# A change to a kernel

A Trainium2 kernel in raw Bass. Each change is traced through the code before it is run; then its result is given, and at the end why.

## The inputs

From the reference program:

~~~python
kernel_name = 'mk_metaformer_d1_conv_nchw256_0f2dba'
_drawn_inputs = setup_inputs
def setup_inputs(seed: int = 0):
    np.random.seed(seed)
    _w = jnp.asarray
    def _rec_inputs():
        import jax
        import jax.numpy as jnp
        _gk = jax.random.key(seed)
        x = -0.0009896 + 1 * jax.random.normal(jax.random.fold_in(_gk, 1), (2, 256, 56, 56), jnp.float32)
        return x
    x = _rec_inputs()
    def _L0_conv_setup():
        import jax, jax.numpy as jnp
        import numpy as np
        K = 7
        NH = 8
        def _window_start(L, k):
            i = jnp.arange(L)
            return jnp.clip(i - k // 2, 0, L - k)
        key = jax.random.key(seed)
        ks = jax.random.split(key, 5)
        B, C, H, W = (2, 256, 56, 56)
        return {'x': jax.random.normal(ks[0], (B, C, H, W), dtype=jnp.float32), 'w_qkv': jax.random.normal(ks[1], (3 * C, C), dtype=jnp.float32) * 0.02, 'b_qkv': jnp.zeros((3 * C,), dtype=jnp.float32), 'rpb': jax.random.normal(ks[2], (NH, 2 * K - 1, 2 * K - 1), dtype=jnp.float32) * 0.02, 'w_proj': jax.random.normal(ks[3], (C, C), dtype=jnp.float32) * 0.02, 'b_proj': jnp.zeros((C,), dtype=jnp.float32)}
    _L0_conv_all = _L0_conv_setup()
    _L0_conv_in = {k: v for k, v in _L0_conv_all.items() if k in ('w_qkv', 'b_qkv', 'rpb', 'w_proj', 'b_proj', )}
    del _L0_conv_all
    def _L0_ffn_setup():
        import jax, jax.numpy as jnp
        import numpy as np
        TOP_K = 2
        key = jax.random.key(seed)
        ks = jax.random.split(key, 4)
        B, L, D, H, E = (8, 4096, 256, 1024, 8)
        s = 0.02
        return {'x': jax.random.normal(ks[0], (B, L, D), jnp.float32), 'Wg': jax.random.normal(ks[1], (D, E), jnp.float32) * s, 'bg': jnp.zeros((E,), jnp.float32), 'W1': jax.random.normal(ks[2], (E, D, H), jnp.float32) * s, 'b1': jnp.zeros((E, H), jnp.float32), 'W2': jax.random.normal(ks[3], (E, H, D), jnp.float32) * s, 'b2': jnp.zeros((E, D), jnp.float32)}
    _L0_ffn_all = _L0_ffn_setup()
    _L0_ffn_in = {k: v for k, v in _L0_ffn_all.items() if k in ('Wg', 'bg', 'W1', 'b1', 'W2', 'b2', )}
    del _L0_ffn_all
    return {
        "x": x,
        "L0_conv_w_qkv": _L0_conv_in["w_qkv"],
        "L0_conv_b_qkv": _L0_conv_in["b_qkv"],
        "L0_conv_rpb": _L0_conv_in["rpb"],
        "L0_conv_w_proj": _L0_conv_in["w_proj"],
        "L0_conv_b_proj": _L0_conv_in["b_proj"],
        "L0_ffn_Wg": _L0_ffn_in["Wg"],
        "L0_ffn_bg": _L0_ffn_in["bg"],
        "L0_ffn_W1": _L0_ffn_in["W1"],
        "L0_ffn_b1": _L0_ffn_in["b1"],
        "L0_ffn_W2": _L0_ffn_in["W2"],
        "L0_ffn_b2": _L0_ffn_in["b2"],
    }
def setup_inputs(seed=0):
    import zlib
    import numpy as np
    out = dict(_drawn_inputs(seed))
    spreads = {'L0_conv_b_qkv': (0.0, 0.1),
     'L0_conv_b_proj': (0.0, 0.1),
     'L0_ffn_bg': (0.0, 0.1),
     'L0_ffn_b1': (0.0, 0.307),
     'L0_ffn_b2': (0.0, 0.1)}
    factors = {'L0_conv_w_qkv': 3.096, 'L0_conv_rpb': 28.237}
    for name, (base, spread) in spreads.items():
        noise = np.random.default_rng([zlib.crc32(name.encode()), seed]).standard_normal(out[name].shape)
        drawn = base * np.exp(spread * noise) if base else spread * noise
        out[name] = jnp.asarray(drawn.astype(out[name].dtype))
    for name, factor in factors.items():
        out[name] = (out[name] * factor).astype(out[name].dtype)
    return out
~~~

## The kernel

This version passes the check below. Parts that the changes do not touch are left out, as marked.

~~~python
import math
import concourse.bass as bass
from concourse import mybir
from contextlib import ExitStack
F32 = mybir.dt.float32
F16 = mybir.dt.float16
BF16 = mybir.dt.bfloat16
I32 = mybir.dt.int32
U32 = mybir.dt.uint32
ALU = mybir.AluOpType
ACT = mybir.ActivationFunctionType
AX = mybir.AxisListType
B, C, H, W = 2, 256, 56, 56
# ... lines 14 to 19 left out
QT = 112
# ... lines 21 to 24 left out
KEYS = KR * KCOL
BANDS = H // QR
COLS = W // QC
BAND = QR * W
GROUPS = TOKENS // BAND
TPG = BAND // QT
# ... lines 31 to 38 left out
E, FH = 8, 1024
HC = FH // 128
ST = 256
CHOICES = 2 * TOKENS
HT = ST // 2
NT = ((CHOICES + E * (HT - 1)) // HT + 1) // 2
PAIRS = E // 2
PAIR0 = NT - PAIRS - 3
# ... lines 47 to 49 left out
TAIL = C
ROW = TAIL + 1 + 2 * E
# ... lines 52 to 54 left out
WSCALE = 64.0
# ... lines 56 to 62 left out
def attention_tiles(nc, c):
    def sb(name, shape, dt):
        return c.enter_context(nc.sbuf_tensor("h_" + name, shape, dt))
    def sem(name):
        return c.enter_context(nc.semaphore("h_" + name))
# ... lines 68 to 83 left out
def k_part(src, s, r0, h):
    return src[:, 2 + h, bass.ds(s * H * W + r0 * W, KR * W)].rearrange("(h d) n -> d h n", d=HD)
def q_part(src, s, r, h):
    return src[:, h, bass.ds(s * H * W + r * BAND, BAND)].rearrange("(h d) n -> d h n", d=HD)
# ... lines 88 to 103 left out
def load_values(queue, ht, v_rows, s, t, r0):
    grid = v_rows.rearrange("(b h w) c -> b h w c", b=B, h=H)
    for j in range(2):
        queue.dma_start(ht["v"][:, t, j, :], grid[s, bass.ds(r0 + j * KC_ROWS, KC_ROWS), key_col(t):key_col(t) + KCOL, :]
                        ).then_inc(ht["v_in"][t], 16)
def stage_a(nc, x, wqkv, bqk, brow, rpb, w1, ident, rpb_pad, rpb_cols, qk_hi, qk_lo, v_rows, bias, w1s, ht, q_mask, k_mask,
            ident16, bproj, op):
    with ExitStack() as c:
        def sb(name, shape, dt):
            return c.enter_context(nc.sbuf_tensor(name, shape, dt))
        def sem(name):
            return c.enter_context(nc.semaphore(name))
# ... lines 116 to 125 left out
        xg = sb("a_x", [QT, 2, TPG, C], F32)
# ... lines 127 to 138 left out
        ps_q = c.enter_context(nc.psum_tensor("a_ps_q", [128, 4, 512], F32))
# ... lines 140 to 177 left out
        def w1_part(n, e, s):
            return w1s[:, bass.ds(e, 1), n, s * WCH:(s + 1) * WCH].rearrange("p a n -> p (a n)")
        with nc.Block() as block:
            @block.sync
            def _(sp):
                def load(s, tok):
                    sp.dma_start(xg[:, s], x[bass.ds(tok, BAND), :].rearrange("(t p) c -> p t c", p=QT)
                                 ).then_inc(x_in[s], 16)
                def load_w1(s, e):
                    sp.dma_start(w1_in[:, s], w1[:, bass.ds(e, 1), s * WCH:(s + 1) * WCH
                                                 ].rearrange("p a n -> p (a n)")).then_inc(w1_ld[s], 16)
                def step(s, tok, e, more):
# ... lines 190 to 196 left out
                    sp.dma_start(qk_hi[:, :, bass.ds(tok, BAND)], o_hi[:, s]).then_inc(stored_hi[s], 16)
                    sp.dma_start(qk_lo[:, :, bass.ds(tok, BAND)], o_lo[:, s]).then_inc(stored_lo[s], 16)
                    sp.wait_ge(v_out, s + 1)
                    sp.dma_start(v_rows[bass.ds(tok, BAND), :].rearrange("(t p) c -> p t c", p=QT),
# ... lines 201 to 232 left out
            def _(dve):
# ... lines 234 to 238 left out
                def normalise(s):
                    dve.wait_ge(x_in[s], 16)
                    dve.sem_inc(x_in[s], -16)
                    for t in range(TPG):
                        last = dve.bn_stats(st6[:, s, t, :], xg[:, s, t, :])
# ... lines 244 to 248 left out
                def scale(s):
# ... lines 250 to 254 left out
                    for t in range(TPG):
                        last = dve.tensor_scalar(xn[:, s, t, :], xg[:, s, t, :], st2[:, s, t, 0:1], rs[:, s, t:t + 1],
                                                 ALU.subtract, ALU.mult)
# ... lines 258 to 262 left out
                def step(s, ahead, last):
# ... lines 264 to 267 left out
                    for m in range(4):
# ... lines 269 to 271 left out
                        else:
                            low = dve.scalar_tensor_tensor(kept(o_lo, s, m), chunk(ps_q, m), b_qk[:, m:m + 1],
                                                           kept(o_hi, s, m), ALU.add, ALU.subtract)
# ... lines 275 to 293 left out
                def bias_rows():
                    link(dve.tensor_scalar(b_f[:, 0:C], b_f[:, 0:C], HD ** -0.5, None, ALU.mult), 1)
# ... lines 296 to 308 left out
                dve.tensor_scalar(w_f[:, :, 0:C], w_f[:, :, 0:C], HD ** -0.5, None, ALU.mult).then_inc(scaled, 1)
# ... lines 310 to 343 left out
            def _(act):
# ... lines 345 to 355 left out
                def w1_high(s, e):
                    act.wait_ge(w1_ld[s], 16)
                    act.sem_inc(w1_ld[s], -16)
                    act.activation(w1_part(0, e, s), w1_in[:, s], ACT.Copy, scale=WSCALE)
                def w1_scaled(s):
                    act.activation(w1_in[:, s], w1_in[:, s], ACT.Copy, scale=WSCALE).then_inc(w1_hi, 1)
# ... lines 362 to 447 left out
            def _(pe):
# ... lines 449 to 458 left out
                def step(s, last):
                    pe.wait_ge(xt_ok, 1)
                    pe.sem_inc(xt_ok, -1)
                    for m in range(4):
                        if m < 2:
                            pe.matmul(ps_q[:, m, 0:BAND], b_rows[:, m * 128:(m + 1) * 128], even[:, :], start=True, stop=False)
                        for n in range(3 * KC):
                            (w, xx), k = parts[n % 3], n // 3
                            mm = pe.matmul(ps_q[:, m, 0:BAND], w[:, k, m * 128:(m + 1) * 128], xx[:, s, k, :],
                                           start=n == 0 and m >= 2, stop=n == 3 * KC - 1)
                        mm.then_inc(q_ok, 1)
# ... lines 470 to 473 left out
                    for t in range(TPG):
                        out = ps_v[0:QT, t // 2, (t % 2) * C:(t % 2 + 1) * C]
                        pe.matmul(out, even[:, 0:QT], b_rows[:, C:2 * C], start=True, stop=False)
                        for n in range(3 * KC):
                            (w, xx), k = parts[n % 3], n // 3
                            mm = pe.matmul(out, xx[:, s, k, t * QT:(t + 1) * QT], w[:, k, 2 * C:3 * C],
                                           start=False, stop=n == 3 * KC - 1)
                        if t % 2:
                            mm.then_inc(v_ok, 1)
# ... lines 483 to 490 left out
def projection_rows(nc, c):
    def sb(name, shape, dt):
        return c.enter_context(nc.sbuf_tensor("p_" + name, shape, dt))
    return {
# ... lines 495 to 499 left out
        "b_ld": c.enter_context(nc.semaphore("p_b_ld")), "b_step": c.enter_context(nc.semaphore("p_b_step")),
    }
def opening(nc, c):
    def sb(name, shape, dt):
        return c.enter_context(nc.sbuf_tensor("o_" + name, shape, dt, side="right"))
    def sem(name):
        return c.enter_context(nc.semaphore("o_" + name))
# ... lines 507 to 525 left out
def stage_b(nc, qk_hi, qk_lo, v_rows, bias, q_mask, k_mask, ident16, attn, x, wproj, wg, bg, ident, consts, tri,
            tok_no, tile_consts, op, ht):
    with ExitStack() as c:
        def sb(name, shape, dt):
            return c.enter_context(nc.sbuf_tensor(name, shape, dt))
        def sem(name):
            return c.enter_context(nc.semaphore(name))
# ... lines 533 to 544 left out
        ps_s = c.enter_context(nc.psum_tensor("b_ps_s", [128, 4, 512], F32))
# ... lines 546 to 575 left out
        def store_half(queue, r, n, h):
            s, t = n // COLS, n % COLS
            queue.dma_start(tiles[s, bass.ds(r * COLS + t, 1), :, h * 128:(h + 1) * 128].rearrange("a q c -> (a q) c"),
# ... lines 579 to 581 left out
        with nc.Block() as block:
# ... lines 583 to 636 left out
            def _(pe):
# ... lines 638 to 641 left out
                def scores(j, opens):
# ... lines 643 to 648 left out
                    for u in range(2):
                        hp = 2 * (j % SPT) + u
                        for rows, q, k in ((128, q_st1, k_st1), (96, q_st2, k_st2)):
                            mm = pe.matmul(ps_s[:, j % 4, u * KEYS:(u + 1) * KEYS],
# ... lines 653 to 656 left out
                    mm.then_inc(s_ok, 1)
# ... lines 658 to 711 left out
            def _(dve):
                dve.wait_ge(clear, 1)
                def bias_and_max(j, u, off):
# ... lines 715 to 717 left out
                    dve.tensor_tensor_reduce(
                        out=s_sb[:, j % RING, u * KEYS:(u + 1) * KEYS].rearrange("p (r w) -> p r w", w=KCOL),
                        in0=ps_s[:, j % 4, u * KEYS:(u + 1) * KEYS].rearrange("p (r w) -> p r w", w=KCOL),
                        in1=bias[:, hp, y:y + KR, xx:xx + KCOL], scale=-1.0, scalar=3.0e38, op0=ALU.add, op1=ALU.min,
# ... lines 722 to 724 left out
                def pair(off, first, last):
# ... lines 726 to 738 left out
                    def normalise(n):
# ... lines 740 to 742 left out
                        for h in range(2):
                            lanes = slice(h * TQ, (h + 1) * TQ)
                            done = dve.tensor_tensor(
                                o_sb[lanes, n % COLS], heads(n)[lanes, :, h * HD:(h + 1) * HD],
                                inv[lanes, n % 2, :].rearrange("p (a b) -> p a b", b=1).to_broadcast([TQ, HP, HD]),
                                ALU.mult)
# ... lines 749 to 839 left out
def stage_c(nc, x, attn, w2, b1, b2, ident16, x1_out, slots_dram, spare, carry, w2s, keep, op):
    with ExitStack() as c:
        def sb(name, shape, dt):
            return c.enter_context(nc.sbuf_tensor(name, shape, dt))
        def sem(name):
            return c.enter_context(nc.semaphore(name))
# ... lines 846 to 869 left out
        past = sb("c_past", [1, NT, E], F32)
        move = sb("c_move", [1, NT, E], F32)
        start = sb("c_start", [1, NT], F32)
        pad_no = sb("c_pad_no", [1, E], I32)
        expert_f = sb("c_expert_f", [1, NT], F32)
# ... lines 875 to 884 left out
        tile_no = tc[0:1, E + 1:E + 1 + NT]
        full_at = tc[0:1, E + 1 + NT:E + 1 + NT + MAXT]
# ... lines 887 to 925 left out
        with nc.Block() as block:
            @block.sync
            def _(sp):
# ... lines 929 to 963 left out
                for e in range(E // 2):
                    row = sp.value_load(pad_no[0:1, e:e + 1], min_val=0, max_val=ROWS - ST)
                    sp.dma_start(slots_dram[bass.ds(row, ST), :], spare).then_inc(pad_in, 16)
# ... lines 967 to 1037 left out
            def _(act):
# ... lines 1039 to 1064 left out
                def high_w2(p):
                    act.wait_ge(w2_ld[p % 2], 16 * (p // 2 + 1))
                    act.activation(w2_part(0, p), w_in[:, p % 2], ACT.Copy, scale=WSCALE).then_inc(w2_hi, 1)
# ... lines 1068 to 1080 left out
                for e in range(E // 2, E):
                    row = act.value_load(pad_no[0:1, e:e + 1], min_val=0, max_val=ROWS - ST)
                    act.dma_start(slots_dram[bass.ds(row, ST), :], spare).then_inc(pad_in, 16)
            @block.gpsimd
            def _(pool):
                def send(i):
# ... lines 1087 to 1089 left out
                    for b in range(2 * groups(i)):
                        pool.indirect_dma_start(out=slots_dram, out_offset=bass.IndirectOffsetOnAxis(
                            ap=slot[:, s, b:b + 1], axis=0), in_=xs[:, s, b // 2, :], in_offset=None).then_inc(sent[s], 16)
# ... lines 1093 to 1097 left out
            def _(dve):
# ... lines 1099 to 1103 left out
                def residual(i):
# ... lines 1105 to 1110 left out
                    if n == GPS:
                        dve.tensor_tensor(x1[:, s].rearrange("p (b g) c -> p b (g c)", b=2), ps_p[:, :, :],
                                          x_sb[:, s].rearrange("p (b g) c -> p b (g c)", b=2), ALU.add).then_inc(add_ok, 1)
                    else:
                        dve.tensor_tensor(x1[:, s, 0:n, :].rearrange("p g c -> p (g c)"), ps_p[:, 0, 0:n * C],
                                          x_sb[:, s, 0:n, :].rearrange("p g c -> p (g c)"), ALU.add).then_inc(add_ok, 1)
# ... lines 1117 to 1123 left out
                def scales(i):
# ... lines 1125 to 1127 left out
                    dve.scalar_tensor_tensor(shift[:, s, 0:n], st2[:, s, 0:n, 0], -1.0, rs[:, s, 0:n], ALU.mult, ALU.mult
                                             ).then_inc(ab_ok, 1)
                def choose(i):
# ... lines 1131 to 1137 left out
                    lg, top = xs_f[:, r, 0:n, TAIL + 1:TAIL + 1 + E], xs_f[:, r, 0:n, TAIL + 1 + E:ROW]
                    if n < GPS:
                        dve.memset(hot[:, s, 2 * n, :], 0.0)
                    link(dve.tensor_tensor(lg, ps_g[:, 0:n * E].rearrange("p (g e) -> p g e", g=n),
                                           b_g[:, :].rearrange("p (a e) -> p a e", a=1).to_broadcast([128, n, E]), ALU.add))
# ... lines 1143 to 1152 left out
                def place(i):
                    r, s, n = i % XS_RING, i % 2, 2 * groups(i)
                    dve.wait_ge(rank_ok, i + 1)
                    dve.tensor_tensor(pos[:, 0:n, :], ps_r[:, 0:n * E].rearrange("p (b e) -> p b e", e=E),
                                      carry[:, :].rearrange("p (a e) -> p a e", a=1).to_broadcast([128, n, E]), ALU.add)
                    link(dve.tensor_copy(xs[:, r, 0:n // 2, TAIL], tok_sb[:, begin(i):begin(i + 1)]))
                    dve.tensor_tensor(carry[:, :], ps_r[:, n * E:(n + 1) * E], carry[:, :], ALU.add).then_inc(pos_ok, 1)
                    link(dve.tensor_tensor(pos[:, 0:n, :], pos[:, 0:n, :], hot[:, s, 0:n, :], ALU.mult))
                    link(dve.tensor_reduce(row_f[:, 0:n], pos[:, 0:n, :], AX.X, ALU.add))
# ... lines 1162 to 1167 left out
                def low_w2(p):
                    dve.wait_ge(w2_hi, p + 1)
                    dve.scalar_tensor_tensor(w2_part(1, p), w_in[:, p % 2], WSCALE, w2_part(0, p), ALU.mult, ALU.subtract
                                             ).then_inc(w2_free, 1)
                def tables():
# ... lines 1173 to 1180 left out
                    link(dve.tensor_reduce(n_t[:, :], fill[:, :, :], AX.X, ALU.add))
                    link(dve.tensor_tensor_scan(n_end[:, 1:E + 1], ones[:, :], n_t[:, :], 0.0, ALU.mult, ALU.add))
                    link(dve.scalar_tensor_tensor(first[:, :], n_end[:, :], -float(ST), at_expert, ALU.mult, ALU.add))
                    link(dve.tensor_tensor(past[:, :, :], tile_no.rearrange("p (t a) -> p t a", a=1).to_broadcast([1, NT, E]),
                                           n_end[:, 1:E + 1].rearrange("p (a e) -> p a e", a=1).to_broadcast([1, NT, E]),
                                           ALU.is_ge))
                    link(dve.tensor_reduce(expert_f[:, :], past[:, :, 0:E - 1], AX.X, ALU.add))
                    dve.tensor_copy(keep["tile_expert"][:, :], expert_f[:, :])
                    link(dve.tensor_tensor(jump[:, :], first[:, 1:E + 1], first[:, 0:E], ALU.subtract))
                    link(dve.tensor_tensor(move[:, :, :], past[:, :, :], jump[:, :].rearrange("p (a e) -> p a e", a=1
                                                                                            ).to_broadcast([1, NT, E]),
                                           ALU.mult))
                    link(dve.tensor_reduce(start[:, :], move[:, :, :], AX.X, ALU.add))
                    link(dve.scalar_tensor_tensor(keep["row_no"][:, :], tile_no, float(ST), start[:, :], ALU.mult, ALU.add))
# ... lines 1195 to 1207 left out
def tables():
# ... lines 1209 to 1211 left out
    order = np.concatenate([np.arange(PAIR0), np.arange(NT - PAIRS, NT), np.arange(PAIR0, NT - PAIRS)])
# ... lines 1213 to 1217 left out
    spare[:, TAIL] = TOKENS + np.arange(ST)
# ... lines 1219 to 1222 left out
T_CONSTS = E + 1 + NT + MAXT + 2 * E
def stage_e(nc, slots_dram, out, w1s, w2s, keep, tc, cf):
    with ExitStack() as c:
        def sb(name, shape, dt):
            return c.enter_context(nc.sbuf_tensor(name, shape, dt))
        def sem(name):
            return c.enter_context(nc.semaphore(name))
        U = 4
        LOOPED = NT // U * U - 2 * U
        assert LOOPED + 2 <= PAIR0
        halves = range(PAIR0, PAIR0 + PAIRS)
        id_e, b1_sb, b2_sb = keep["id"], keep["b1"], keep["b2"]
        tile_expert, row_no = keep["tile_expert"], keep["row_no"]
        xg = sb("e_xg", [128, U, 2, ROW], I32)
# ... lines 1237 to 1240 left out
        y_f = sb("e_y_f", [128, 2, 2, C], F32)
        euler = sb("e_euler", [128, 2], F32)
        invert = sb("e_invert", [128, 2], F32)
        gap = sb("e_gap", [128, U, 2, 2], F32)
        ex = sb("e_ex", [128, 2], F32)
        gate = sb("e_gate", [128, U, 2], F32)
        y_sb = sb("e_y", [128, 2, 2, C], F32)
# ... lines 1248 to 1260 left out
        ps_h = c.enter_context(nc.psum_tensor("e_ps_h", [128, 4, 512], F32))
        ps_y = c.enter_context(nc.psum_tensor("e_ps_y", [128, 2, 512], F32))
        xg16 = xg[:, :, :, :].bitcast(F16)
        xg_f = xg[:, :, :, :].bitcast(F32)
        xg_in = [sem(f"e_xg_in{i}") for i in range(U)]
# ... lines 1266 to 1272 left out
        y_ok = sem("e_y_ok")
        yf_ok = sem("e_yf_ok")
        y_out = sem("e_y_out")
        y_free = sem("e_y_free")
        y_done = sem("e_y_done")
        gap_ok = sem("e_gap_ok")
        sum_ok = sem("e_sum_ok")
        pow_ok = sem("e_pow_ok")
        gate_ok = sem("e_gate_ok")
        table_step = sem("e_table_step")
        halves_ok = sem("e_halves_ok")
        with nc.Block() as block:
            @block.sync
            def _(sp):
                def load(j, n):
                    row = sp.value_load(row_no[0:1, bass.ds(n, 1)], min_val=0, max_val=ROWS - ST)
                    sp.dma_start(xg[:, j], slots_dram[bass.ds(row, ST), :].rearrange("(h p) c -> p h c", p=128)
                                 ).then_inc(xg_in[j], 16)
                for j in range(U):
                    load(j, j)
                with sp.Fori(0, LOOPED // U - 1) as i:
                    for j in range(U):
                        sp.wait_ge(xg_free, 1)
                        sp.sem_inc(xg_free, -1)
                        load(j, U * (i + 1) + j)
                sp.wait_ge(halves_ok, 2)
                for n in range(LOOPED, NT):
                    sp.wait_ge(xg_free, 1)
                    sp.sem_inc(xg_free, -1)
                    if n not in halves:
                        load(n % U, n)
                        continue
                    for h in range(2):
                        u = 2 * (n - PAIR0) + h
                        row = sp.value_load(half_row[0:1, u:u + 1], min_val=0, max_val=ROWS - HT)
                        sp.dma_start(xg[:, n % U, h], slots_dram[bass.ds(row, HT), :]).then_inc(xg_in[n % U], 16)
            @block.gpsimd
            def _(pool):
                def weigh(j):
                    pool.wait_ge(gap_ok, 1)
                    pool.sem_inc(gap_ok, -1)
                    pool.tensor_tensor(ex[:, :], gap[:, j, :, 0], gap[:, j, :, 1], ALU.add).then_inc(sum_ok, 1)
                    pool.wait_ge(sum_ok, 1)
                    pool.sem_inc(sum_ok, -1)
                    pool.tensor_tensor(ex[:, :], euler[:, :], ex[:, :], ALU.pow).then_inc(pow_ok, 1)
                    pool.wait_ge(pow_ok, 1)
                    pool.sem_inc(pow_ok, -1)
                    pool.tensor_scalar(ex[:, :], ex[:, :], 1.0, None, ALU.add).then_inc(sum_ok, 1)
                    pool.wait_ge(sum_ok, 1)
                    pool.sem_inc(sum_ok, -1)
                    pool.tensor_tensor(gate[:, j, :], ex[:, :], invert[:, :], ALU.pow).then_inc(gate_ok, 1)
                    pool.wait_ge(gate_ok, 1)
                    pool.sem_inc(gate_ok, -1)
                def send(j, n, apart=False):
                    s = j % 2
                    pool.wait_ge(yf_ok, 1)
                    pool.sem_inc(yf_ok, -1)
                    if n is not None:
                        pool.wait_ge(y_done, 32 * n)
                        pool.sem_inc(xg_free, 1)
                    for h in range(2):
                        last = pool.tensor_scalar(y_sb[:, s, h, :], y_f[:, s, h, :], gate[:, j, h:h + 1], None, ALU.mult)
                    last.then_inc(y_out, 1)
                    pool.wait_ge(y_out, 1)
                    pool.sem_inc(y_out, -1)
                    pool.sem_inc(y_free, 1)
                    for h in range(2):
                        if h and apart:
                            pool.wait_ge(y_done, 32 * n + 16)
                        pool.indirect_dma_start(out=out, out_offset=bass.IndirectOffsetOnAxis(
                            ap=xg[:, j, h, TAIL:TAIL + 1], axis=0), in_=y_sb[:, s, h, :], in_offset=None,
                            compute_op=ALU.add).then_inc(y_done, 16)
                pool.memset(euler[:, :], math.e)
                pool.memset(invert[:, :], -1.0).then_inc(gate_ok, 1)
                pool.wait_ge(gate_ok, 1)
                pool.sem_inc(gate_ok, -1)
                weigh(0)
                weigh(1)
                for j in range(U):
                    weigh((j + 2) % U)
                    send(j, j if j else None)
                with pool.Fori(1, LOOPED // U) as i:
# ... lines 1355 to 1364 stand in the diff
                def turn(m):
                    landed = 32 if m in halves else 16
                    pe.wait_ge(xg_in[m % U], landed)
                    pe.sem_inc(xg_in[m % U], -landed)
                    for h in range(2):
                        for q in range(4):
                            last = pe.transpose(ps_x[:, (4 * h + q) * 128:(4 * h + q + 1) * 128],
                                                xg16[:, m % U, h, q * 128:(q + 1) * 128], id_e[:, :])
                    last.then_inc(x_tr, 1)
                def up(m, e, first):
                    s = m % 2
                    pe.wait_ge(xt_ok, 1)
                    pe.sem_inc(xt_ok, -1)
                    for hc in range(HC):
                        if not first or hc >= 4:
                            pe.wait_ge(gs_ok, hc - 3 + (0 if first else HC))
                        n = 0
                        for k in range(KC):
                            for w, p in ((0, 0), (0, 1), (1, 0)):
                                a = k * FH + hc * 128
                                mm = pe.matmul(ps_h[:, hc % 4, 0:ST],
                                               w1s[:, bass.ds(e, 1), w, a:a + 128].rearrange("p a n -> p (a n)"),
                                               xt[:, s, :, 2 * p + k, :], start=n == 0, stop=n == 3 * KC - 1)
                                n += 1
                        mm.then_inc(h_ok, 1)
                    if not first:
                        pe.sem_inc(gs_ok, -HC)
                def up_halves(m, experts):
                    s = m % 2
                    pe.wait_ge(xt_ok, 1)
                    pe.sem_inc(xt_ok, -1)
                    for hc in range(HC):
                        pe.wait_ge(gs_ok, hc - 3 + HC)
                        for h, e in enumerate(experts):
                            n = 0
                            for k in range(KC):
                                for w, p in ((0, 0), (0, 1), (1, 0)):
                                    a = k * FH + hc * 128
                                    mm = pe.matmul(ps_h[:, hc % 4, h * HT:(h + 1) * HT],
                                                   w1s[:, bass.ds(e, 1), w, a:a + 128].rearrange("p a n -> p (a n)"),
                                                   xt[:, s, h, 2 * p + k, :], start=n == 0, stop=n == 3 * KC - 1)
# ... lines 1406 to 1423 stand in the diff
                    return pe.value_load(half_expert[0:1, u:u + 1], min_val=0, max_val=E - 1)
                turn(0)
                up(0, expert(0), True)
                turn(1)
                with pe.Fori(0, LOOPED // U) as i:
                    e = expert(U * i)
                    for j in range(U):
                        after = expert(U * i + j + 1)
                        up(j + 1, after, False)
                        turn(j + 2)
                        down(j, (e, e))
                        e = after
                e = expert(LOOPED)
                now = (e, e)
                pe.wait_ge(halves_ok, 2)
                for n in range(LOOPED, NT):
                    if n + 1 == NT:
                        pe.wait_ge(gs_ok, HC)
                    elif n + 1 in halves:
                        u = 2 * (n + 1 - PAIR0)
                        up_halves(n + 1, (expert_of_half(u), expert_of_half(u + 1)))
                        after = (expert_of_half(u), expert_of_half(u + 1))
                    else:
                        e = expert(n + 1)
                        after = (e, e)
# ... lines 1449 to 1455 stand in the diff
                for n in range(NT):
                    if n in halves:
                        if n == PAIR0:
                            act.wait_ge(halves_ok, 2)
                        u = 2 * (n - PAIR0)
                        experts = [act.value_load(half_expert[0:1, u + h:u + h + 1], min_val=0, max_val=E - 1) for h in range(2)]
                        for hc in range(HC):
                            act.wait_ge(h_ok, n * HC + hc + 1)
                            for h, e in enumerate(experts):
                                last = act.activation(gf[:, hc % 4, h * HT:(h + 1) * HT], ps_h[:, hc % 4, h * HT:(h + 1) * HT],
                                                      ACT.Gelu, bias=b1_sb[:, bass.ds(e * HC + hc, 1)], scale=1.0 / WSCALE)
                            last.then_inc(g_ok, 1)
                        continue
                    e = act.value_load(tile_expert[0:1, n:n + 1], min_val=0, max_val=E - 1)
                    for hc in range(HC):
                        act.wait_ge(h_ok, n * HC + hc + 1)
                        act.activation(gf[:, hc % 4, :], ps_h[:, hc % 4, 0:ST], ACT.Gelu,
                                       bias=b1_sb[:, bass.ds(e * HC + hc, 1)], scale=1.0 / WSCALE).then_inc(g_ok, 1)
            @block.vector
            def _(dve):
                def link(ins, n):
                    ins.then_inc(table_step, 1)
                    dve.wait_ge(table_step, n)
                def row8(ap):
                    return ap.rearrange("p (a e) -> p a e", a=1)
                def column8(ap):
                    return ap.rearrange("p (e a) -> p e a", a=1)
                def half_tables():
                    at_expert = tc[0:1, 0:E]
                    k = E + 1 + NT + MAXT
                    want, half_at = tc[0:1, k:k + E], tc[0:1, k + E:k + 2 * E]
                    dve.memset(ones[:, :], 1.0)
                    dve.scalar_tensor_tensor(begins[:, :], keep["n_t"][:, :], float(ST), at_expert, ALU.mult, ALU.add)
                    for q, src in enumerate((row_no, tile_expert)):
                        last = dve.tensor_copy(full_no[:, q, :].rearrange("p (t a) -> p t a", a=2),
                                               src[0:1, PAIR0:PAIR0 + PAIRS].rearrange("p (t a) -> p t a", a=1
                                                                                       ).to_broadcast([1, PAIRS, 2]))
                    link(dve.scalar_tensor_tensor(rest[:, :], keep["n_t"][:, :], -float(ST), keep["cnt"][:, :],
                                                  ALU.mult, ALU.add), 1)
                    dve.tensor_tensor(full_no[:, 0, :], full_no[:, 0, :], half_at, ALU.add)
                    link(dve.tensor_scalar(some[:, :], rest[:, :], 0.0, None, ALU.is_gt), 2)
                    link(dve.tensor_tensor_scan(count[:, :], ones[:, :], some[:, :], 0.0, ALU.mult, ALU.add), 3)
                    link(dve.tensor_tensor(count[:, :], count[:, :], some[:, :], ALU.mult), 4)
                    link(dve.tensor_tensor(pick[:, :, :], row8(count[:, :]).to_broadcast([1, E, E]),
                                           column8(want).to_broadcast([1, E, E]), ALU.is_equal), 5)
                    dve.tensor_reduce(taken[:, :], pick[:, :, :], AX.X, ALU.add)
                    dve.tensor_tensor(pick_no[:, 0], pick[:, :, :], row8(begins[:, :]).to_broadcast([1, E, E]), ALU.mult)
                    link(dve.tensor_tensor(pick_no[:, 1], pick[:, :, :], row8(cf[0:1, 0:E]).to_broadcast([1, E, E]), ALU.mult), 6)
                    dve.tensor_scalar(taken[:, :], taken[:, :], -1.0, 1.0, ALU.mult, ALU.add)
                    link(dve.tensor_reduce(half_no[:, :, :], pick_no[:, :, :, :], AX.X, ALU.add), 7)
                    link(dve.tensor_tensor(full_no[:, :, :], full_no[:, :, :],
                                           row8(taken[:, :]).to_broadcast([1, 2, E]), ALU.mult), 8)
                    for q, dst in enumerate((half_row, half_expert)):
                        dve.tensor_tensor(dst[:, :], full_no[:, q, :], half_no[:, q, :], ALU.add).then_inc(halves_ok, 1)
                def take_x(m, n, apart=False):
                    j, s = m % U, m % 2
                    if apart:
                        u = 2 * (n - PAIR0)
                        experts = [dve.value_load(half_expert[0:1, u + h:u + h + 1], min_val=0, max_val=E - 1) for h in range(2)]
                    else:
                        e = dve.value_load(tile_expert[0:1, bass.ds(n, 1)], min_val=0, max_val=E - 1)
                        experts = (e, e)
                    dve.wait_ge(x_tr, 1)
                    dve.sem_inc(x_tr, -1)
                    dve.tensor_copy(xt[:, s].rearrange("p h q n -> p (h q n)").bitcast(I32), ps_x[:, :].bitcast(I32)
                                    ).then_inc(xt_ok, 1)
                    for h in range(2):
                        last = dve.tensor_scalar(gap[:, j, h, :], xg_f[:, j, h, TAIL + 1 + E:TAIL + 3 + E],
                                                 xg_f[:, j, h, bass.ds(experts[h] + (TAIL + 1), 1)], 80.0, ALU.subtract, ALU.min)
                    last.then_inc(gap_ok, 1)
                def split(s):
                    for hc in range(HC):
                        dve.wait_ge(g_ok, hc + 1)
                        dve.tensor_copy(g_hi[:, s, hc, :], gf[:, hc % 4, :]).then_inc(hi_ok, 1)
                        dve.wait_ge(hi_ok, hc + 1)
                        dve.tensor_tensor(g_lo[:, s, hc, :], gf[:, hc % 4, :], g_hi[:, s, hc, :], ALU.subtract
                                          ).then_inc(gs_ok, 1)
                    dve.sem_inc(g_ok, -HC)
                    dve.sem_inc(hi_ok, -HC)
                def take_y(j, n, begins, apart=False):
                    s = j % 2
                    if apart:
                        u = 2 * (n - PAIR0)
                        experts = [dve.value_load(half_expert[0:1, u + h:u + h + 1], min_val=0, max_val=E - 1) for h in range(2)]
                    else:
                        e = dve.value_load(tile_expert[0:1, bass.ds(n, 1)], min_val=0, max_val=E - 1)
                    dve.wait_ge(y_ok, 1)
                    dve.sem_inc(y_ok, -1)
                    if not begins:
                        dve.wait_ge(y_free, 1)
                        dve.sem_inc(y_free, -1)
                    if apart:
                        for h in range(2):
                            last = dve.scalar_tensor_tensor(
                                y_f[:, s, h], ps_y[:, s, h * C:(h + 1) * C], 1.0 / WSCALE,
                                b2_sb[:, bass.ds(experts[h], 1), :].rearrange("p a c -> p (a c)"), ALU.mult, ALU.add)
                        last.then_inc(yf_ok, 1)
                        return
                    dve.scalar_tensor_tensor(y_f[:, s], ps_y[:, s, :].rearrange("p (h c) -> p h c", h=2),
                                             1.0 / WSCALE, b2_sb[:, bass.ds(e, 1), :].to_broadcast([128, 2, C]),
                                             ALU.mult, ALU.add).then_inc(yf_ok, 1)
                half_tables()
                take_x(0, 0)
                split(0)
                take_x(1, 1)
                for j in range(U):
                    split(1 - j % 2)
                    take_x(j + 2, j + 2)
                    take_y(j, j, j < 2)
                with dve.Fori(1, LOOPED // U) as i:
                    for j in range(U):
                        split(1 - j % 2)
# ... lines 1568 to 1579 stand in the diff
def masks():
    import numpy as np
    q = np.zeros((32, QR, W), np.float16)
    for i in range(QR):
        q[i, i, :] = 1
    for w in range(W):
        q[QR + w % MODC, :, w] = 1
    k = np.full((3, 32, KR, W), NEG, np.float16)
    for cls, r in enumerate((0, 1, BANDS - 1)):
        r0 = QR * r + row_offset(r)
        for i in range(QR):
            s = min(max(QR * r + i - HALF, 0), H - WIN) - r0
            k[cls, i, s:s + WIN, :] = 0
    for w in range(W):
        a, b = col_windows(w)
        k[:, QR + w % MODC, :, a:b] = 0
    return q.reshape(32, QR, COLS, QC).transpose(0, 1, 3, 2).reshape(32, BAND), k.reshape(3, 32, KR * W)
def program(nc, t, out):
    def scratch(name, shape, dt):
        return nc.dram_tensor(name, shape, dt, kind="Internal").ap()
    qk_hi = scratch("qk_hi", [128, 4, TOKENS], F16)
    qk_lo = scratch("qk_lo", [128, 4, TOKENS], F16)
    v_rows = scratch("v_rows", [TOKENS, VROW], F16)
    rpb_pad = scratch("rpb_pad", [NH, PAD_R, PAD_C], F32)
    rpb_cols = scratch("rpb_cols", [QC, NH, PAD_R, BIAS_C], F32)
    attn = scratch("attn", [TOKENS, C], F32)
    slots = scratch("slots", [ROWS, ROW], I32)
    with ExitStack() as c:
        w1s = c.enter_context(nc.sbuf_tensor("w1s", [128, E, 2, EW], F16))
        op = projection_rows(nc, c)
        with ExitStack() as d:
            bias = d.enter_context(nc.sbuf_tensor("bias", [2 * TQ, HP, BIAS_R, BIAS_C], F32))
            ht = attention_tiles(nc, d)
            stage_a(nc, t["x"], t["wqkv"], t["bqk"], t["brow"], t["rpb"], t["w1"], t["ident"], rpb_pad, rpb_cols,
                    qk_hi, qk_lo, v_rows, bias, w1s, ht, t["q_mask"], t["k_mask"], t["ident16"], t["bproj"], op)
            op.update(opening(nc, c))
            stage_b(nc, qk_hi, qk_lo, v_rows, bias, t["q_mask"], t["k_mask"], t["ident16"], attn, t["x_tiles"], t["wproj"],
                    t["wg"], t["bg"], t["ident"], t["route"], t["tri"], t["tok_no"], t["tiles"], op, ht)
        w2s = c.enter_context(nc.sbuf_tensor("w2s", [128, E, 2, EW], F16))
        carry = c.enter_context(nc.sbuf_tensor("carry", [128, E], F32))
        keep = {n: c.enter_context(nc.sbuf_tensor(f"keep_{n}", shape, dt)) for n, shape, dt in (
            ("id", [128, 128], F16), ("b1", [128, E * HC], F32), ("b2", [128, E, C], F32),
            ("tile_expert", [1, NT], I32), ("row_no", [1, NT], I32), ("n_t", [1, E], F32), ("cnt", [1, E], F32))}
        stage_c(nc, t["x_tiles"], attn, t["w2"], t["b1"], t["b2"], t["ident16"], out, slots, t["spare"], carry, w2s, keep, op)
        stage_e(nc, slots, out, w1s, w2s, keep, op["tc"], op["cf"])
def kernel(**inputs):
    import ml_dtypes
    import numpy as np
    import concourse.bacc as bacc
    from concourse.bass_utils import run_bass_kernel_spmd as run
    rows = np.transpose(inputs["x"], (0, 2, 3, 1))
    q_mask, k_mask = masks()
    paired = 2 * C + np.arange(C).reshape(2, HP, HD).transpose(1, 0, 2).reshape(-1)
    order = np.concatenate([np.arange(2 * C), paired])
    route, tiles, tri, spare, tok_no = tables()
    arrays = {
        "x": rows.reshape(TOKENS, C),
        "x_tiles": rows.reshape(B, BANDS, QR, COLS, QC, C).transpose(0, 1, 3, 2, 4, 5).reshape(TOKENS, C),
        "wqkv": inputs["L0_conv_w_qkv"][order].T.reshape(KC, 128, 3 * C).transpose(1, 0, 2),
        "bqk": inputs["L0_conv_b_qkv"][:2 * C].reshape(4, 128).T,
        "brow": np.concatenate([inputs["L0_conv_b_qkv"][:C], inputs["L0_conv_b_qkv"][order][2 * C:]]).reshape(1, 2 * C),
        "rpb": inputs["L0_conv_rpb"],
        "wproj": inputs["L0_conv_w_proj"].T.reshape(KC, 128, C).transpose(1, 0, 2),
        "bproj": inputs["L0_conv_b_proj"].reshape(1, C),
        "wg": inputs["L0_ffn_Wg"].reshape(KC, 128, E).transpose(1, 0, 2),
        "bg": inputs["L0_ffn_bg"].reshape(1, E),
        "w1": inputs["L0_ffn_W1"].reshape(E, KC, 128, FH).transpose(2, 0, 1, 3).reshape(128, E, EW),
        "b1": inputs["L0_ffn_b1"].reshape(E * HC, 128).T,
        "w2": inputs["L0_ffn_W2"].reshape(E, HC, 128, C).transpose(2, 0, 1, 3).reshape(128, E, EW),
        "b2": inputs["L0_ffn_b2"].reshape(1, E * C),
        "ident": np.eye(128, dtype=np.float32),
        "ident16": np.eye(128, dtype=np.float16),
        "q_mask": q_mask,
        "k_mask": k_mask,
        "route": route,
        "tiles": tiles,
        "tri": tri.astype(ml_dtypes.bfloat16),
        "spare": spare,
        "tok_no": tok_no,
    }
# ... lines 1660 to 1668 left out
~~~

## The check

Each version is built for the chip and then run in the instruction-level simulator with its race detector on. The run must end, and the outputs must be finite and agree with the reference within bounds. A version can fail by a data race, a semaphore race, a deadlock, NaN or inf, wrong values, a read of memory that it has not written, or a refusal by the build. The simulator fills memory that was never written with NaN and refuses most reads of bytes that still belong to an earlier tile. The race detector takes semaphore waits and drains, with what follows from them, as order. Queue order serves between TensorE's matmuls and transposes, except in the row-tile case below; on another engine it does not order a compute instruction's write after an earlier compute instruction's read, whatever the distance. It also counts as data races, when nothing orders them, two engines on one PSUM bank and 32-partition quadrant, reads included; two matmuls from different row tiles of one tiling mode into one bank and quadrant; and two Pool instructions in which different Q7 cores both read or both write the same 16 partitions, the cores being counted from each operand's start partition. A wait on an engine's compute instruction covers its earlier compute instructions. Most reads of SBUF or PSUM bytes last written under another tensor's name are refused, padding included.

## Change 1, to the kernel above

~~~diff
--- before.py
+++ after.py
@@ -1355,10 +1355,21 @@
                     for j in range(U):
                         weigh((j + 2) % U)
                         send(j, U * i + j)
-                for n in range(LOOPED, NT):
+                for n in range(LOOPED, NT - 1):
                     if n + 2 < NT:
                         weigh((n + 2) % U)
                     send(n % U, n, n in halves)
+                j = (NT - 1) % U
+                for h in range(2):
+                    pool.wait_ge(yf_ok, h + 1)
+                    pool.tensor_scalar(y_sb[:, j % 2, h, :], y_f[:, j % 2, h, :], gate[:, j, h:h + 1], None, ALU.mult
+                                       ).then_inc(y_out, 1)
+                    pool.wait_ge(y_out, h + 1)
+                    if h == 0:
+                        pool.wait_ge(y_done, 32 * (NT - 1))
+                    pool.indirect_dma_start(out=out, out_offset=bass.IndirectOffsetOnAxis(
+                        ap=xg[:, j, h, TAIL:TAIL + 1], axis=0), in_=y_sb[:, j % 2, h, :], in_offset=None,
+                        compute_op=ALU.add).then_inc(y_done, 16)
                 pool.wait_ge(y_done, 32 * NT)
             @block.tensor
             def _(pe):
@@ -1406,18 +1417,19 @@
                                     n += 1
                         mm.then_inc(h_ok, 1)
                     pe.sem_inc(gs_ok, -HC)
-                def down(m, experts):
+                def down(m, experts, apart=False):
                     s = m % 2
                     for h in range(2):
                         n = 0
                         for hc in range(HC):
                             for g, w in ((g_hi, 0), (g_hi, 1), (g_lo, 0)):
                                 a = hc * C
-                                mm = pe.matmul(ps_y[:, s, h * C:(h + 1) * C], g[:, s, hc, h * 128:(h + 1) * 128],
+                                mm = pe.matmul(ps_h[:, 0, 0:C] if apart and h else ps_y[:, s, h * C:(h + 1) * C], g[:, s, hc, h * 128:(h + 1) * 128],
                                                w2s[:, bass.ds(experts[h], 1), w, a:a + C].rearrange("p a n -> p (a n)"),
                                                start=n == 0, stop=n == 3 * HC - 1)
                                 n += 1
-                    mm.then_inc(y_ok, 1)
+                        if h or apart:
+                            mm.then_inc(y_ok, 1)
                 def expert(n):
                     return pe.value_load(tile_expert[0:1, bass.ds(n, 1)], min_val=0, max_val=E - 1)
                 def expert_of_half(u):
@@ -1449,7 +1461,7 @@
                         up(n + 1, e, False)
                     if n + 2 < NT:
                         turn(n + 2)
-                    down(n, now)
+                    down(n, now, n + 1 == NT)
                     now = after
             @block.scalar
             def _(act):
@@ -1568,12 +1580,19 @@
                         take_x(j + 2, U * i + j + 2)
                         take_y(j, U * i + j, False)
                 dve.wait_ge(halves_ok, 2)
-                for n in range(LOOPED, NT):
-                    if n + 1 < NT:
-                        split((n + 1) % 2)
+                for n in range(LOOPED, NT - 1):
+                    split((n + 1) % 2)
                     if n + 2 < NT:
                         take_x((n + 2) % U, n + 2, n + 2 in halves)
                     take_y(n % U, n, False, n in halves)
+                s = (NT - 1) % U % 2
+                e = dve.value_load(tile_expert[0:1, NT - 1:NT], min_val=0, max_val=E - 1)
+                dve.wait_ge(y_free, 1)
+                for h in range(2):
+                    dve.wait_ge(y_ok, h + 1)
+                    dve.scalar_tensor_tensor(y_f[:, s, h], ps_h[:, 0, 0:C] if h else ps_y[:, s, 0:C], 1.0 / WSCALE,
+                                             b2_sb[:, bass.ds(e, 1), :].rearrange("p a c -> p (a c)"), ALU.mult, ALU.add
+                                             ).then_inc(yf_ok, 1)
 def col_windows(q):
     s = min(max(q - HALF, 0), W - WIN)
     return s, s + WIN
~~~

### Trace

1. The diff, hunk by hunk.
 - Pool: the tail loop stops at NT - 2. The last tile is unrolled into two halves using `yf_ok`, `y_out` and `y_done`, with buffers `y_f`, `y_sb`, `gate` and `xg`. It has no decrements, no `xg_free` increment and no `y_free` increment.
 - TensorE `down`: new flag `apart`. Half 1 goes to `ps_h[:, 0, 0:C]`, and `y_ok` is incremented once per half.
 - TensorE tail: `down(n, now, n + 1 == NT)`.
 - VectorE: the loop stops at NT - 2, and the last tile is read in two halves, from `ps_y` then `ps_h`. It waits `y_free` once and `y_ok` at 1 and 2, and increments `yf_ok` twice.

2. Numbers. TOKENS = 2·56·56 = 6272 and CHOICES = 12544. NT = ((12544 + 8·127)//128 + 1)//2 = (105 + 1)//2 = 53. PAIR0 = 53 - 4 - 3 = 46, so halves are 46 to 49, and LOOPED = 52 - 8 = 44. The last tile is 52, with ring slot 52 % 4 = 0 and parity 0. It is not in `halves`, so one expert serves both 128-row halves, and `tile_expert[52]` is the right source.

3. `down` on ordinary tiles. With `apart` False, `if h or apart` fires only at h = 1 on that half's last matmul. That is one `y_ok` increment at the same point as before, and the destination expression gives `ps_y` for both halves. The Fori calls `down(j, (e, e))` and the tail tiles 44 to 51 are unchanged. For tile 52 there are two increments, each on a matmul with `stop` true.

4. Is `ps_h` bank 0 free when tile 52's half 1 overwrites it? Its last writer was `up(52)` at hc = 4, and its last reader is the Gelu of tile 52 at hc = 4. At n = 52 TensorE does `pe.wait_ge(gs_ok, HC)`. The value before it: `up(52)` waits up to 7 - 3 + 8 = 12 and subtracts 8, which uses up split(51). So reaching 8 needs all eight increments of split(52). Each follows `dve.wait_ge(g_ok, hc + 1)`, met by the Gelu of that hc. The chain ACT read, `g_ok`, VectorE, `gs_ok`, TensorE is complete for all eight chunks, so no ScalarE access to any `ps_h` bank remains. The earlier TensorE writes there are by the same engine over the full array, ordered by the queue.

5. Does start clear something live in that bank? As the Trainium skill's PSUM page states, the first matmul of a group clears the bits of its whole bank on the quadrants it writes. In bank 0 of `ps_h` the old contents are dead, and half 1 is the only open group. Half 0 in `ps_y` bank 0 has already finished. The output is 128 partitions by 256 fp32, which is 1 KiB and inside one bank. Values are the same 24-matmul sum as before.

6. Can VectorE meet TensorE in one bank? VectorE reads `ps_y[:, 0, 0:C]` after `y_ok` reaches 1 while TensorE writes half 1. Those matmuls now target `ps_h` bank 0, so the banks differ. This answers the concern that an early read of half 0 would collide with half 1. The read of `ps_h` waits for `y_ok` 2, after TensorE's last matmul. take_y(51) reads `ps_y` bank 1, which tile 52 never touches.

7. Was `ps_y` bank 0 drained of tile 50? VectorE's order is take_y(50) in iteration 50, then split(52) at the head of iteration 51. TensorE waits for split(52)'s last `gs_ok`, and that wait covers VectorE's earlier instructions, take_y(50) included.

8. `y_ok` counts. Tiles 0 to 51 give 52 increments and take_y decrements 52 times. down(52) may run before take_y(51), so the value can reach 3. take_y(51) needs 1, and TensorE's increments arrive in order with tile 51 first. Its own `sem_inc(y_ok, -1)` precedes the new waits. Afterwards 1 means half 0 and 2 means half 1. No false meeting is possible.

9. `y_free` without a decrement. Tiles 2 to 51 took 50. A value of at least 1 then means 51 releases, sends 0 to 50. send(50) was the last reader of `y_f` slot 0, and its release follows its `y_out` wait. Both halves of `y_f[:, 0]` may be written. No later wait uses `y_free`, so the missing subtraction leaves nothing wrong.

10. `yf_ok`. take_y(51) gives the 52nd increment and the new halves give the 53rd and 54th. send(51) waits for 1 and subtracts 1. If VectorE ran ahead the value can be 3, and the 52nd increment still came first. Pool then waits 1 for half 0 and 2 for half 1, exactly matching `.then_inc(yf_ok, 1)` inside the h loop. Pool reading half 0 while VectorE writes half 1 touches different 1 KiB ranges per partition.

11. Pool writes `y_sb[:, 0, 0, :]` before its `y_done` wait at 32·52. Can tile 50's scatter still be reading that slot? send(51) earlier did `pool.wait_ge(y_done, 32 * n)` with n = 51, so 1632 was reached. Only 51·32 = 1632 increments had been issued by then, so both scatters of tile 50 had landed. Tile 51's scatters, possibly still in flight, read `y_sb` slot 1. The moved multiply is safe for both halves.

12. `y_out` was returned to 0 by send(51). The new increments make 1 then 2, matched by waits `h + 1`. Each scatter follows its own multiply's wait. Half 1's multiply writes bytes apart from those half 0's scatter reads.

13. Accumulation into `out`. The Trainium skill's DMA page warns that an accumulate beside another access of the same bytes loses updates. Half 0 is issued after `y_done` reaches 1664, so tile 51's are landed. Half 1 flies beside half 0, but both belong to one expert, where each token appears once and padding rows carry distinct numbers. send with `apart` False issued both halves unseparated too, and tile 52 was such a tile. The end wait is 32·53 = 1696 = 1664 + 32.

14. `gate[:, 0]` for tile 52 comes from weigh((50 + 2) % 4), run at n = 50 and finished through `gate_ok`. The loop at n = 51 skips weigh. VectorE's take_x(52) at n = 50 supplies the matching `gap_ok`.

15. Missing `xg_free`. SP's load of tile 52 is its 49th wait, and sends 1 to 49 give 49 increments. Those of 50 to 52 are surplus, so nothing hangs. Slot 0 is never reloaded after tile 52, so the index column stays intact for both scatters.

16. Operand legality. `y_f[:, s, h]`, the PSUM slices and the rearranged `b2_sb` row are all [128, 256] fp32. There is one PSUM input per VectorE instruction, and Pool touches only SBUF. `tile_expert[0:1, 52:53]` is one int32 with the same bounds. No allocation is added. Register limits are not printed, and one load replaces the one inside take_y.

17. Weighing. The riskiest new access is TensorE's write of half 1 into `ps_h` bank 0 against the Gelu reads. It closes with `pe.wait_ge(gs_ok, HC)`. The early Pool write of `y_sb` closes with send(51)'s `y_done` wait. No count is short and no path waits on itself. The forecast is that the version passes.

Verdict before the run: it passes the check (chance of passing: 95 in 100).

### Result

The version passed the check.

## Why change 1 passed

A near version failed with a data race:

~~~text
PsumBankConflict: PSUM bank conflict (core 0): DVE READ(e_ps_y) and the earlier PE WRITE(e_ps_y) both use PSUM bank 5, partitions 0-31, and nothing orders them: the earlier instruction is PE instruction #11826 and engine DVE is only synchronized with PE instructions through #11805.
Prior Instruction I-15651 :  PE Matmult out=[dt.float32@e_ps_y_set+256:[[1024, 128], [1, 256]]] in=[dt.float16@w2s_set:R[PE_tmp_15617][[32768, 128], [1, 256]], dt.float16@e_g_lo_set+1664:[[4096, 128], [1, 128]]] start_tensor_calc=False stop_tensor_calc=False tile_size=(128, 128) tile_position=(0, 0) 
[cut]
~~~

From that version to this one:

~~~diff
--- before.py
+++ after.py
@@ -1425,5 +1425,5 @@
                             for g, w in ((g_hi, 0), (g_hi, 1), (g_lo, 0)):
                                 a = hc * C
-                                mm = pe.matmul(ps_y[:, s, h * C:(h + 1) * C], g[:, s, hc, h * 128:(h + 1) * 128],
+                                mm = pe.matmul(ps_h[:, 0, 0:C] if apart and h else ps_y[:, s, h * C:(h + 1) * C], g[:, s, hc, h * 128:(h + 1) * 128],
                                                w2s[:, bass.ds(experts[h], 1), w, a:a + C].rearrange("p a n -> p (a n)"),
                                                start=n == 0, stop=n == 3 * HC - 1)
@@ -1591,5 +1591,5 @@
                 for h in range(2):
                     dve.wait_ge(y_ok, h + 1)
-                    dve.scalar_tensor_tensor(y_f[:, s, h], ps_y[:, s, h * C:(h + 1) * C], 1.0 / WSCALE,
+                    dve.scalar_tensor_tensor(y_f[:, s, h], ps_h[:, 0, 0:C] if h else ps_y[:, s, 0:C], 1.0 / WSCALE,
                                              b2_sb[:, bass.ds(e, 1), :].rearrange("p a c -> p (a c)"), ALU.mult, ALU.add
                                              ).then_inc(yf_ok, 1)
~~~

The easiest place to break is VectorE reading half 0's sums while TensorE still runs half 1. `down` now increments `y_ok` once per half, so `dve.wait_ge(y_ok, h + 1)` admits the h = 0 read after only 24 of 48 matmuls. The near version put both halves in one bank of `ps_y`. Its message names a DVE read and a PE write at `e_ps_y_set+256`, with DVE synchronized through #11805 and the write at #11826, 21 later. The operand `e_g_lo_set+1664` is 6·256 + 128: hc = 6, half 1, the 21st matmul of that half. Disjoint columns do not help. The check counts two engines on one bank and quadrant, and the PSUM page reports a hardware error for it.

Here `ps_h[:, 0, 0:C] if apart and h else ps_y[...]` sends half 1 to another bank, and the h = 1 read waits for `y_ok` at 2. The borrowed bank is idle: before `down(52)`, `pe.wait_ge(gs_ok, HC)` needs all eight increments of split(52). Each follows a `g_ok` wait, so every Gelu read of `ps_h` has ended. The passing kernel kept both halves in one bank safely, because its single `y_ok` increment came after the last matmul.

The trace in hindsight. The forecast was right. Step 6 decided it by separating the banks, and step 4 closed the reuse of `ps_h` bank 0. Step 15 is false in one place: "Those of 50 to 52 are surplus". The unrolled last tile increments no `xg_free`, so only the increments of sends 50 and 51 are surplus; the 49 needed come from sends 1 to 49 as stated. Step 16 left register limits open because they are not printed; the build's acceptance settles that for this version. The pass also agrees with the counts of steps 8 to 10, whose waits run without matching decrements, and with the early Pool multiply of step 11.

To carry over. When a PSUM result is handed over in parts so that another engine can start early, check that the part still being written lies in a different bank or quadrant from the part being read, and that a wait covers the last reader of any bank borrowed for it.
